# A change to a kernel

A Trainium2 kernel in raw Bass. Each change is traced through the code before it is run; then its result is given, and at the end why.

## The kernel

This version passes the check below. Parts that the changes do not touch are left out, as marked.

~~~python
from contextlib import ExitStack
import concourse.bass as bass
from concourse import mybir
P = 128
G = 5
SUP = G * P
HALF = SUP // 2
WIN = 32
R0 = 6
R1 = 6
MUL = 8
D = 4 * MUL
HID = 64
BLK = MUL * MUL
WN = 4 * BLK
PC = 5 * MUL
C110 = 3 ** -0.5
PEG = 3
GB = 8
GT = G - 1
JG = 4
# ... lines 22 to 24 left out
I32 = mybir.dt.int32
ALU = mybir.AluOpType
ACT = mybir.ActivationFunctionType
AX = mybir.AxisListType.X
def largest_divisor(n, most):
    return max(k for k in range(1, most + 1) if n % k == 0)
def gnn_two_layers(nc, x, src_t, src_pe, dst_flat, dst_t, ew_t, sh_t, ft, w1_2, b1_2, w2_2, si_mat, iota,
                   rows, ident, stacked, b2_2, marks, out):
    N = x.shape[0]
    S = src_t.shape[0]
    T = S * G
    NP = largest_divisor(N, 125)
    J = N // NP
    GR = J // JG
    GU = largest_divisor(GR, 5)
    CH = GR // GU
    SPP = largest_divisor(S, 125)
    SK = S // SPP
    NWIN = -(-N // WIN)
    AW = NWIN * WIN + WIN
    NC = -(-N // (GB * P))
# ... lines 46 to 51 stand in the diff
        return b + (r - k) // ring, (r - k) % ring
    with ExitStack() as ctx:
        def sb(name, shape, dt=F32):
            return ctx.enter_context(nc.sbuf_tensor(name, shape, dt))
        def psum(name, shape):
            return ctx.enter_context(nc.psum_tensor(name, shape, F32))
        def sem(name):
            return ctx.enter_context(nc.semaphore(name))
        def sems(name, ring):
            return [sem(f"{name}{r}") for r in range(ring)]
        h0_dram = nc.dram_tensor("h0_table", [N, D], F32).ap()
        h1_dram = nc.dram_tensor("h1_table", [N, D], F32).ap()
        base_dram = nc.dram_tensor("base_table", [S], I32).ap()
        key_dram = nc.dram_tensor("key_table", [S, 1, P], F32).ap()
        span_dram = nc.dram_tensor("span_table", [S], I32).ap()
        w_ps = psum("w_ps", [P, 2, 3, 512])
        hp_ps = psum("hp_ps", [P, 512])
# ... lines 69 to 74 left out
        fold_ps = w_ps[:].rearrange("p q k n -> p (q k) n")
        total0_ps = [fold_ps[0:D, PEG + q, 0:WIN] for q in range(2)]
        hidden_ps = [w_ps[:, q, 2, 0:HALF] for q in range(2)]
        iota_ps, rows_ps = hp_ps[:, 0:WIN], hp_ps[:, WIN:WIN + GB]
        acc = sb("acc", [D, AW])
        x_sb = sb("x_sb", [NP, J * D])
        big = sb("big", [P, max(J * D, KD)])
# ... lines 82 to 91 stand in the diff
        base_bc = sb("base_bc", [P, S], I32)
        least, most = sb("least", [SPP, SK]), sb("most", [SPP, SK])
        least_i, span_i = sb("least_i", [SPP, SK], I32), sb("span_i", [SPP, SK], I32)
        iota_sb = sb("iota_sb", [P, WIN])
        rows_sb = sb("rows_sb", [P, GB])
# ... lines 97 to 108 left out
        idx = sb("idx", [P, R0, G], I32)
# ... lines 110 to 122 left out
        parts = stage_flat[:, 0:3 * KD // 2].bitcast(BF16).rearrange("p (t c b d) -> p t c b d", t=3, c=NC, b=GB)
        flat_parts = parts.rearrange("p t c b d -> p t (c b d)")
        table = big[:, 0:KD]
        table_halves = [slice(0, KD // 2), slice(KD // 2, KD)]
        pick = [prod[:, t].rearrange("p g i c -> p (g i c)")[:, 0:GB * P // 2].bitcast(BF16).rearrange(
            "p (b e) -> p b e", b=GB) for t in range(PEG)]
# ... lines 129 to 134 stand in the diff
            sem(n) for n in ("x_in", "dst_in", "dstt_in", "const_in", "part_in"))
        key_cut, key_out, consts_ready = sem("key_cut"), sem("key_out"), sem("consts_ready")
        reduced, table_ready, tab_out, tab_in, rel_ready = (
            sem(n) for n in ("reduced", "table_ready", "tab_out", "tab_in", "rel_ready"))
        cleared, ones_set = sem("cleared"), sem("ones_set")
        w2_scaled, bias_step, bias_ready = sem("w2_scaled"), sem("bias_step"), sem("bias_ready")
        norm_step, var_step, var_ready, std_ready, h_ready, h_out = (
            sem(n) for n in ("norm_step", "var_step", "var_ready", "std_ready", "h_ready", "h_out"))
        act_staged, pool_staged, folded, added = ([sem(f"{n}{layer}") for layer in (0, 1)] for n in (
            "act_staged", "pool_staged", "folded", "added"))
        res_out = sem("res_out")
        si_scaled, feat_staged, turned, turned_copied, si_done, si_added = (
            sem(n) for n in ("si_scaled", "feat_staged", "turned", "turned_copied", "si_done", "si_added"))
        idx0_in, z0_in, ew_in = (sems(n, R0) for n in ("idx0_in", "z0_in", "ew_in"))
        msg0_ready, sum0_ready, acc0_done = sem("msg0_ready"), sem("sum0_ready"), sem("acc0_done")
        keys_in = [sem(f"keys_in{r}") for r in range(PEG)]
        table_padded, table_in, split_act, split_dve = (
# ... lines 152 to 165 stand in the diff
                for r in range(ring):
                    body(b, r, None)
            for s in range(full * ring, S + lag):
                body(s // ring, s % ring, s)
        def groups(eng, body):
            for k in range(GU):
                body(k, k, True, 0)
            if GR > GU:
                with eng.Fori(1, GR // GU) as g:
                    for k in range(GU):
                        body(g * GU + k, k, False, g)
        assert JG * D == P and G == 5 and 4 * WN == 1024
        def stage_columns(op, n, k, js, staged):
            for j in js:
                col = acc[:, 0:N].rearrange("r (p j) -> r j p", p=NP)[:, bass.ds(n * JG + j, 1), :]
                last = op(stage[j * D:(j + 1) * D, k:k + 1], col)
            last.then_inc(staged, 1)
        span_ready = sem("span_ready")
        wide_free, wide_in, wide_z = ([sem(f"{n}{layer}") for layer in (0, 1)] for n in ("wide_free", "wide_in", "wide_z"))
        wide_step, wide_hot, wide_sum = ([sem(f"{n}{layer}") for layer in (0, 1)] for n in ("wide_step", "wide_hot", "wide_sum"))
        wide_added = [sem("wide_added0"), sem("wide_added1")]
        wide_partial, wide_reduced = sem("wide_partial"), sem("wide_reduced")
        def if_wide(eng):
            eng.wait_ge(span_ready, 1)
            return eng.If(eng.value_load(span_max[0:1, 0:1], min_val=0, max_val=N - 1) >= WIN)
        block = ctx.enter_context(nc.Block())
        @block.sync
# ... lines 193 to 199 stand in the diff
                           (w2_sb, w2_2), (si_raw, si_mat), (b2_sb, b2_2), (marks_sb, marks)):
                sp.dma_start(to[:], of).then_inc(const_in, 16)
            def store_features(turn, dram):
                for c in range(CH):
                    sp.wait_ge(h_ready, turn * CH + c + 1)
                    cols = slice(c * J // CH * D, (c + 1) * J // CH * D)
                    sp.dma_start(dram.rearrange("(p j) d -> p (j d)", p=NP)[:, cols], big[0:NP, cols]).then_inc(h_out, 16)
# ... lines 207 to 224 stand in the diff
                sp.dma_start(base_dram.rearrange("(p k) -> p k", p=SPP), least_i[:]).then_inc(tab_out, 16)
                sp.dma_start(span_dram.rearrange("(p k) -> p k", p=SPP), span_i[:]).then_inc(tab_out, 16)
                load_piece(2)
                sp.wait_ge(tab_out, 32)
                sp.dma_start(base_row[:], base_dram.rearrange("(a s) -> a s", a=1)).then_inc(tab_in, 16)
                sp.dma_start(span_row[:], span_dram.rearrange("(a s) -> a s", a=1)).then_inc(tab_in, 16)
                sp.dma_start(base_bc[:], base_dram.rearrange("(a s) -> a s", a=1).to_broadcast([P, S])
                             ).then_inc(tab_in, 16)
                load_piece(3)
            def load_keys(n, r, s):
                if s is None or s >= PEG:
                    sp.wait_ge(pick_ready, n - PEG + 1)
                    sp.nop(nofuse=True)
                sp.dma_start(key[:, r % PEG, :], key_dram[n].to_broadcast([P, P])).then_inc(keys_in[r % PEG], 16)
            def load0(b, r, s):
                n = b * R0 + r
                if s is None or s >= R0:
                    sp.wait_ge(z0_in[r], b * 16 * GT)
                    sp.nop(nofuse=True)
                    sp.wait_ge(msg0_ready, n - R0 + 1)
                    sp.nop(nofuse=True)
                sp.dma_start(idx[:, r, :], src_t[n]).then_inc(idx0_in[r], 16)
# ... lines 247 to 256 left out
            def wide_loads(layer, loads):
                with if_wide(sp):
                    with sp.Fori(0, S) as n:
                        sp.wait_ge(wide_free[layer], n + 1)
                        for to, of in loads:
                            sp.dma_start(to, of[n]).then_inc(wide_in[layer], 16)
                    sp.wait_ge(wide_free[layer], S + 1)
            wide_loads(0, [(idx[:, 0, :], src_t), (ew_sb[:, 0, :], ew_t)])
            store_features(1, h1_dram)
            def load1(b, r, s):
                n = b * R1 + r
# ... lines 268 to 292 stand in the diff
                    if s is None or s >= ring:
# ... lines 294 to 300 stand in the diff
                return gather
            pool.wait_ge(ones_set, 2)
# ... lines 303 to 309 stand in the diff
                        pool.wait_ge(wide_in[layer], (n + 1) * 16 * loads)
                        pool.nop(nofuse=True)
                        for u in range(G):
                            pool.indirect_dma_start(
                                z[:, 0, u, :], None, rows,
                                bass.IndirectOffsetOnAxis(ap=idx[:, 0, u:u + 1], axis=0)).then_inc(wide_z[layer], 16)
            wide_gathers(0, h0_dram, 2)
            def pool_stages(layer):
                pool.wait_ge((acc0_done, acc1_done)[layer], S)
                with if_wide(pool):
                    pool.wait_ge(wide_free[layer], S + 1)
                def stage_share(n, k, first, g):
                    if not first:
                        pool.wait_ge(folded[layer], n - GU + 1)
                        pool.nop(nofuse=True)
                    stage_columns(pool.tensor_copy, n, k, (3,), pool_staged[layer])
# ... lines 326 to 335 stand in the diff
        def _(act):
            act.wait_ge(var_ready, 1)
            nc.scalar.activation(st_std[:], st_eps[:], ACT.Sqrt).then_inc(std_ready, 1)
            act.wait_ge(const_in, 16 * 10)
            nc.scalar.activation(si_sb[:], si_raw[:], ACT.Copy, scale=MUL ** -0.5).then_inc(si_scaled, 1)
            for t, n in ((w2_sb, MUL), (b2_sb, 2 * MUL)):
                cols = t[:].rearrange("p (i c) -> p i c", i=n)[:, :, 0:MUL]
                nc.scalar.activation(cols, cols, ACT.Copy, scale=C110).then_inc(w2_scaled, 1)
            nc.scalar.activation(iota_ps, iota_sb[:], ACT.Copy).then_inc(consts_ready, 1)
            nc.scalar.activation(rows_ps, rows_sb[:], ACT.Copy).then_inc(consts_ready, 1)
            act.wait_ge(table_in, 16 * (4 + (N % P > 0)))
            for t in range(2):
                for h, half in enumerate(table_halves):
                    if t > 0:
                        act.wait_ge(split_dve, h + 1)
                    nc.scalar.activation(flat_parts[:, t, half], table[:, half], ACT.Copy).then_inc(split_act, 1)
            def weigh(b, r, s):
                n = b * R0 + r
                act.wait_ge(ew_in[r], (b + 1) * 16)
                act.wait_ge(z0_in[r], (b + 1) * 16 * GT)
                for u in range(G):
                    if u == GT:
                        act.wait_ge(selected, n + 1)
                    last = nc.scalar.activation(z[:, r, u, :], z[:, r, u, :], ACT.Copy, scale=ew_sb[:, r, u:u + 1])
                last.then_inc(msg0_ready, 1)
# ... lines 361 to 364 left out
            def act_stages(staged, folded):
                def stage_share(n, k, first, g):
                    if not first:
                        act.wait_ge(folded, n - GU + 1)
# ... lines 369 to 374 left out
            def stage_feat(n, k, first, g):
                if k == 0:
                    act.wait_ge(h_ready, g + CH + 1)
                    if not first:
                        act.nop(nofuse=True)
                if not first:
                    act.wait_ge(turned, n - GU + 1)
                    act.nop(nofuse=True)
                nc.scalar.activation(feat[0:NP, k], big[0:NP, bass.ds(n * JG * D, JG * D)], ACT.Copy
                                     ).then_inc(feat_staged, 1)
            def copy_turned(n, k):
                act.wait_ge(turned, n + 1)
                nc.scalar.activation(stage[:, k], fold_ps[:, k, 0:NP], ACT.Copy
                                     ).then_inc(turned_copied, 1)
            def si_copies(n, k, first, g):
                stage_feat(n, k, first, g)
                if not first or k >= 1:
                    copy_turned(n - 1, (k - 1) % GU)
            groups(act, si_copies)
# ... lines 394 to 401 stand in the diff
            def relu(b, r, s):
                n = b * R1 + r
                if s is None or s < S:
                    if s == 0:
                        act.wait_ge(ones_set, 2)
                    act.wait_ge(hidpre_ready, n + 1)
                    if s is None or s >= 2:
# ... lines 409 to 412 left out
                bv, v = before(b, r, R1, 1)
                if s is None or s >= 2:
                    act.wait_ge(hot1_ready, n - 1)
                for u in range(G):
# ... lines 417 to 430 stand in the diff
                    act.wait_ge(hidpre_ready, n + S + 1)
                    act.nop(nofuse=True)
                    relu_hidden(0).then_inc(hid_ready, 1)
                    act.wait_ge(wide_z[1], (n + 1) * 16 * G)
                    act.nop(nofuse=True)
                    act.wait_ge(wide_in[1], (n + 1) * 48)
                    act.nop(nofuse=True)
# ... lines 438 to 441 left out
        def _(pe):
            def sum0(b, r, s):
# ... lines 444 to 447 left out
                if s is None or s < S:
                    pe.wait_ge(pick_ready, n + 1)
                    if s is None or s >= PEG:
                        pe.wait_ge(selected, n - PEG + 1)
                    for blk in range(GB):
                        for t in range(3):
                            mm = pe.matmul(fold_ps[:, k, 0:NC * D], pick[k][:, blk, :], parts[:, t, :, blk, :],
                                           start=(blk == 0 and t == 0), stop=(blk == GB - 1 and t == 2))
                    mm.then_inc(picked, 1)
                if s is None or s >= 4:
# ... lines 458 to 461 left out
                    for u in range(G):
                        mm = pe.matmul(total0_ps[v % 2], z[:, v, u, :], onehot[:, v, u, :],
# ... lines 464 to 474 left out
            def wide_sums0(turn):
                for u in range(G):
                    mm = pe.matmul(total0_ps[0], z[:, 0, u, :], onehot[:, 0, u, :],
# ... lines 478 to 510 left out
            def weights(q):
                for k, cols in enumerate((2 * WN, 2 * WN, WN)):
                    rows = slice(32 * k, 32 * k + 3)
                    pe.matmul(w_ps[:, q, k, 0:cols], ones_sb[rows, :], b2_rows[rows, 0:cols], start=True, stop=False)
                for j in range(2):
                    for k in range(2):
                        half = slice(k * HID, (k + 1) * HID)
                        pe.matmul(w_ps[:, q, k, j * WN:(j + 1) * WN], hid[half, q, j * P:(j + 1) * P], w2_sb[half, :],
                                  start=False, stop=(j == 1))
                for k in range(2):
                    half = slice(k * HID, (k + 1) * HID)
                    mm = pe.matmul(w_ps[half, q, 2, 0:WN], hid[half, q, 2 * P:HALF], w2_sb[half, :], start=False, stop=True)
                return mm
            def window_sums(r, v):
                quarter = MUL * PC // 4
                def columns(u):
                    return prod[:, v, u].rearrange("p i c -> p (i c)")
# ... lines 528 to 534 left out
                for k in range(4):
                    cols = slice(k * quarter, (k + 1) * quarter)
                    mm = pe.matmul(sums_ps[part(k), cols], onehot[:, r, G - 1, :], columns(G - 1)[:, cols],
# ... lines 538 to 542 left out
            def edge_layer(b, r, s):
                n = b * R1 + r
                q = r % 2
                if s == 0:
                    pe.wait_ge(si_added, GR)
                    pe.wait_ge(bias_ready, 1)
                if s is None or 2 <= s <= S + 1:
                    pe.wait_ge(wts_used, n - 1)
                elif s >= S + 2:
                    pe.wait_ge(acc1_done, n - 5)
# ... lines 553 to 565 stand in the diff
                    pe.wait_ge(sum1_reduced, n - 3)
                    total = fold_sums(q, q)
                if s is None or s < S:
# ... lines 569 to 575 stand in the diff
                hidden(0, 0).then_inc(hidpre_ready, 1)
                pe.wait_ge(hid_ready, n + S + 1)
                pe.nop(nofuse=True)
                weights(0).then_inc(wts_ready, 1)
            def wide_sums1(turn):
                window_sums(0, 0).then_inc(wide_partial, 1)
                pe.wait_ge(wide_reduced, turn + 1)
                pe.nop(nofuse=True)
                return fold_sums(0, 0)
            wide_sums(1, wide_weights, wide_sums1)
            folds(1)
        @block.vector
# ... lines 588 to 605 stand in the diff
                nc.vector.tensor_tensor(columns(squares), columns(big), columns(big), ALU.mult).then_inc(norm_step, 1)
            def normalise(turn, step):
                dve.wait_ge(norm_step, step)
                nc.vector.tensor_reduce(st_var[:], view(squares), AX, ALU.add).then_inc(var_step, 1)
                dve.wait_ge(var_step, turn * 2 + 1)
                nc.vector.tensor_scalar(st_eps[:], st_var[:], 1.0 / D, EPS, ALU.mult, ALU.add).then_inc(var_ready, 1)
# ... lines 612 to 614 left out
                for c in range(CH):
                    cols = slice(c * J // CH, (c + 1) * J // CH)
                    nc.vector.scalar_tensor_tensor(
                        view(big)[:, cols], view(big)[:, cols], 0.0,
                        st_inv[:, cols].unsqueeze(2).to_broadcast([NP, J // CH, D]),
                        ALU.max, ALU.mult).then_inc(h_ready, 1)
            dve.wait_ge(part_in, 16)
# ... lines 622 to 631 stand in the diff
            nc.vector.tensor_copy(least_i[:], least[:]).then_inc(table_ready, 1)
            nc.vector.tensor_tensor(span_i[:], most[:], least[:], ALU.subtract).then_inc(table_ready, 1)
            dve.wait_ge(dstt_in, 16)
            dve.wait_ge(tab_in, 48)
            nc.vector.tensor_tensor(rel_sb[:].rearrange("p (s g) -> p s g", g=G),
                                    rel_sb[:].bitcast(I32).rearrange("p (s g) -> p s g", g=G),
                                    base_bc[:].unsqueeze(2).to_broadcast([P, S, G]),
                                    ALU.subtract).then_inc(rel_ready, 1)
            nc.vector.tensor_reduce(span_max[:], span_row[:], AX, ALU.max).then_inc(span_ready, 1)
            dve.wait_ge(rel_ready, 1)
            dve.wait_ge(const_in, 16 * 10)
            for t in range(2):
                for h, half in enumerate(table_halves):
                    dve.wait_ge(split_act, t * 2 + h + 1)
                    rest = flat_parts[:, 2, half] if t else table[:, half]
# ... lines 647 to 649 left out
            first, second = b2_rest[:, 0], b2_rest[:, 1]
            nc.vector.tensor_copy(b2_rows[:], b2_sb[:]).then_inc(bias_step, 1)
            dve.wait_ge(bias_step, 1)
            nc.vector.tensor_tensor(first, b2_sb[:], b2_rows[:], ALU.subtract).then_inc(bias_step, 1)
            dve.wait_ge(bias_step, 2)
            nc.vector.tensor_copy(b2_rows[:], first).then_inc(bias_step, 1)
            dve.wait_ge(bias_step, 3)
            nc.vector.tensor_tensor(second, first, b2_rows[:], ALU.subtract).then_inc(bias_step, 1)
# ... lines 658 to 671 left out
            def take_sums(n, s, base, done, total_ps):
                if s is None or s >= 1:
                    dve.wait_ge(done, n)
                at = acc[:, bass.ds(base, WIN)]
# ... lines 676 to 684 left out
            def select_group(n, b, r):
                k = r % PEG
                done = n * 3
# ... lines 688 to 701 left out
            def layer0(b, r, s):
# ... lines 703 to 707 left out
                if s is None or 3 <= s <= S + 2:
                    bv, v = before(b, r, R0, 3)
# ... lines 710 to 718 left out
            def wide_supertiles(layer, before, last_add, total_ps, between=lambda turn: None):
                free, stepped, hot, summed = wide_free[layer], wide_step[layer], wide_hot[layer], wide_sum[layer]
                added = wide_added[layer]
                with if_wide(dve):
# ... lines 723 to 725 left out
                    with dve.Fori(0, S) as n:
# ... lines 727 to 732 left out
                        nc.vector.tensor_tensor(wide_dst[:], rel, base_bc[:, bass.ds(n, 1)].to_broadcast([P, G]),
                                                ALU.add).then_inc(stepped, 1)
                        dve.wait_ge(stepped, n * 3 + 2)
                        nc.vector.tensor_tensor(wide_dst[:], wide_dst[:], wide_near[:], ALU.add).then_inc(stepped, 1)
                        dve.wait_ge(stepped, n * 3 + 3)
                        dve.nop(nofuse=True)
                        with dve.Fori(0, NWIN) as w:
                            turn = n * NWIN + w
                            nc.vector.tensor_tensor(
                                onehot[:, 0], iota_sb[:].unsqueeze(1).to_broadcast([P, G, WIN]),
                                wide_dst[:].unsqueeze(2).to_broadcast([P, G, WIN]), ALU.is_equal).then_inc(hot, 1)
# ... lines 744 to 746 left out
                            nc.vector.tensor_scalar(wide_dst[:], wide_dst[:], float(-WIN), None, ALU.add
                                                    ).then_inc(added, 1)
                            at = acc[:, bass.ds(w * WIN, WIN)]
                            nc.vector.tensor_tensor(at, at, total_ps, ALU.add).then_inc(added, 1)
                            dve.wait_ge(added, turn * 2 + 2)
                            dve.nop(nofuse=True)
                        dve.engine_nop().then_inc(free, 1)
            def wide_messages0(n):
                dve.wait_ge(wide_in[0], (n + 1) * 32)
# ... lines 756 to 776 stand in the diff
            def reduce_sums(k):
                nc.vector.tensor_reduce(reduced_sb[:, k, :, 0],
                                        sums_i[:, :, 0:2 * MUL].rearrange("p i (b o) -> p o i b", b=2),
                                        mybir.AxisListType.XY, ALU.add)
# ... lines 781 to 787 stand in the diff
                cf = coef[:, q].rearrange("p g i c -> p (g i) c")
                pr = prod[:, v].rearrange("p g i c -> p (g i) c")
                z_g = z[:, r].rearrange("p g (i c) -> p g i c", c=4)
                z_s = z[:, r].rearrange("p g (i c) -> p (g i) c", c=4)[:, :, 0:1]
                sh1 = sh_sb[:, r, :, 1:4]
                nc.vector.tensor_tensor(vsh[:], z_g[:, :, :, 1:4], sh1.unsqueeze(2).to_broadcast([P, G, MUL, 3]),
                                        ALU.mult).then_inc(prod_step, 1)
                step(1)
                nc.vector.tensor_reduce(cf[:, :, 0], vsh[:].rearrange("p g i m -> p (g i) m"), AX, ALU.add
                                        ).then_inc(prod_step, 1)
                dve.wait_ge(wts_ready, ready)
                nc.vector.tensor_tensor(p011[:].rearrange("p g i o -> p (g i) o"), wts[:, :, 2 * MUL:3 * MUL],
                                        z_s.to_broadcast([P, G * MUL, MUL]), ALU.mult).then_inc(prod_step, 1)
                take()
                dve.wait_ge(coef_ready, n + 1)
                nc.vector.tensor_tensor(pr[:, :, 2 * MUL:PC].rearrange("p e (m o) -> p e m o", m=3),
                                        wts[:, :, 3 * MUL:4 * MUL].unsqueeze(2).to_broadcast([P, G * MUL, 3, MUL]),
                                        cf[:, :, 2:5].unsqueeze(3).to_broadcast([P, G * MUL, 3, MUL]), ALU.mult)
                step(2)
                nc.vector.tensor_tensor(pr[:, :, 0:2 * MUL].rearrange("p e (b o) -> p e b o", b=2),
# ... lines 808 to 813 stand in the diff
                reduce()
                step(4)
# ... lines 816 to 826 stand in the diff
                        take_sums(n - 4, None if s is None else s - 4, base, acc1_done, total1_ps[q])
                def reduce():
# ... lines 829 to 852 stand in the diff
    from concourse.bass_utils import run_bass_kernel_spmd
    a = {k: np.ascontiguousarray(v) for k, v in inputs.items()}
    N, E = a["x"].shape[0], a["src"].shape[0]
    S = E // SUP
    assert S * SUP == E
# ... lines 858 to 900 left out
~~~

## The check

Each version is built for the chip and then run in the instruction-level simulator with its race detector on. The run must end, and the outputs must be finite and agree with the reference within bounds. A version can fail by a data race, a semaphore race, a deadlock, NaN or inf, wrong values, a read of memory that it has not written, or a refusal by the build. The simulator fills memory that was never written with NaN and refuses most reads of bytes that still belong to an earlier tile. The race detector takes semaphore waits and drains, with what follows from them, as order. Queue order serves between TensorE's matmuls and transposes, except in the row-tile case below; on another engine it does not order a compute instruction's write after an earlier compute instruction's read, whatever the distance. It also counts as data races, when nothing orders them, two engines on one PSUM bank and 32-partition quadrant, reads included; two matmuls from different row tiles of one tiling mode into one bank and quadrant; and two Pool instructions in which different Q7 cores both read or both write the same 16 partitions, the cores being counted from each operand's start partition. A wait on an engine's compute instruction covers its earlier compute instructions. Most reads of SBUF or PSUM bytes last written under another tensor's name are refused, padding included.

## Change 1, to the kernel above

~~~diff
--- before.py
+++ after.py
@@ -46,6 +46,12 @@
     KD = NC * GB * D
     assert NC * D <= 512
     assert J % JG == 0 and S // R0 >= 2 and GU >= 2
+    def on_pe(r):
+        return r % 2 == 0
+    def nth(b, r, k=0):
+        return (b - 1) * (R1 // 2) + (r + k) // 2
+    def arrivals(b, r):
+        return 16 * (G + b * (GT if on_pe(r) else G))
     def uses(r):
         return S // R0 + (1 if r < S % R0 else 0)
     def before(b, r, ring, k):
@@ -82,10 +88,10 @@
         st_sum, st_neg, st_var = (sb(n, [NP, J]) for n in ("st_sum", "st_neg", "st_var"))
         st_eps, st_std, st_inv = (sb(n, [NP, J]) for n in ("st_eps", "st_std", "st_inv"))
         stage_flat = sb("stage", [P, max(GU * NP, 3 * KD // 2)])
-        squares = sb("squares", [NP, J * D])
+        squares = sb("squares", [P, J * D])
         stage = stage_flat[:, 0:GU * NP].rearrange("p (k n) -> p k n", k=GU)
         feat = sb("feat", [P, max(GU, PEG), JG * D])
-        dst_sb = sb("dst_sb", [SPP, SK * SUP], I32)
+        dst_sb = sb("dst_sb", [P, SK * SUP], I32)
         rel_sb = sb("rel_sb", [P, T])
         base_row, span_row = sb("base_row", [1, S], I32), sb("span_row", [1, S], I32)
         span_max = sb("span_max", [1, 1], I32)
@@ -129,6 +135,12 @@
         group_prod = prod[:, 0].rearrange("p g i c -> p (g i c)")[:, GB * P // 2:GB * P // 2 + NC * D].rearrange(
             "p (c d) -> p c d", d=D)
         key = feat
+        picked_ps = hp_ps[:, 0:NC * D]
+        pick1 = [squares[:, t * GB * P // 2:(t + 1) * GB * P // 2].bitcast(BF16).rearrange("p (b e) -> p b e", b=GB)
+                 for t in range(PEG)]
+        key1 = dst_sb[:, 0:PEG * P].bitcast(F32).rearrange("p (t e) -> p t e", t=PEG)
+        group1_id, group1_hot = sb("group1_id", [P, 1], I32), sb("group1_hot", [P, NC], F32)
+        group1_prod = squares[:, PEG * GB * P // 2:PEG * GB * P // 2 + NC * D].rearrange("p (c d) -> p c d", d=D)
         key_part, key_low = sb("key_part", [SPP, SK * P], I32), sb("key_low", [SPP, SK * P])
         group_id, group_hot = sb("group_id", [P, 1], I32), sb("group_hot", [P, NC])
         x_in, dst_in, dstt_in, const_in, part_in = (
@@ -152,14 +164,18 @@
             sem(n) for n in ("table_padded", "table_in", "split_act", "split_dve"))
         pick_ready, picked, group_step, selected = (
             sem(n) for n in ("pick_ready", "picked", "group_step", "selected"))
+        keys1_in = [sem(f"keys1_in{t}") for t in range(PEG)]
+        table1_in, split1_act, split1_dve = sem("table1_in"), sem("split1_act"), sem("split1_dve")
+        pick1_ready, picked1, group1_step, selected1 = (
+            sem(n) for n in ("pick1_ready", "picked1", "group1_step", "selected1"))
         idx1_in, z1_in, sh_in, ft_in = (sems(n, R1) for n in ("idx1_in", "z1_in", "sh_in", "ft_in"))
         hidpre_ready, hid_ready, wts_ready, wts_used = (
             sem(n) for n in ("hidpre_ready", "hid_ready", "wts_ready", "wts_used"))
         coef_ready, hot1_ready, near_ready = (sem(n) for n in ("coef_ready", "hot1_ready", "near_ready"))
         prod_step, msg1_ready, sum1_ready, sum1_reduced, acc1_done = (
             sem(n) for n in ("prod_step", "msg1_ready", "sum1_ready", "sum1_reduced", "acc1_done"))
-        def supertiles(eng, ring, body, lag=0):
-            full = S // ring
+        def supertiles(eng, ring, body, lag=0, written_out=0):
+            full = S // ring - written_out
             for s in range(ring):
                 body(0, s, s)
             with eng.Fori(1, full) as b:
@@ -193,7 +209,7 @@
         def _(sp):
             sp.dma_start(x_sb[:], x.rearrange("(p j) d -> p (j d)", p=NP)).then_inc(x_in, 16)
             sp.dma_start(key_part[:], src_pe.rearrange("(p k) e -> p (k e)", p=SPP)).then_inc(part_in, 16)
-            sp.dma_start(dst_sb[:],
+            sp.dma_start(dst_sb[0:SPP],
                          dst_flat.rearrange("(p e) -> p e", p=SPP)).then_inc(dst_in, 16)
             sp.dma_start(rel_sb[:].bitcast(I32), dst_t).then_inc(dstt_in, 16)
             for to, of in ((iota_sb, iota), (rows_sb, rows), (id_sb, ident), (stacked_sb, stacked), (w1_sb, w1_2), (b1_sb, b1_2),
@@ -207,18 +223,21 @@
             sp.wait_ge(key_cut, 2)
             sp.dma_start(key_dram.rearrange("(p k) a e -> p (k a e)", p=SPP), key_low[:]).then_inc(key_out, 16)
             store_features(0, h0_dram)
+            def load_blocks(rows, first, last):
+                return sp.dma_start(table[:, first * D:last * D].rearrange("a (k d) -> a k d", d=D),
+                                    rows[first * P:last * P].rearrange("(k a) d -> a k d", a=P))
+            def load_last_block(rows):
+                whole = N // P
+                return sp.dma_start(table[0:N - whole * P, whole * D:(whole + 1) * D], rows[whole * P:N])
             def load_tables():
                 whole = N // P
                 cuts = [q * whole // 4 for q in range(5)]
                 def load_piece(q):
-                    sp.dma_start(table[:, cuts[q] * D:cuts[q + 1] * D].rearrange("a (k d) -> a k d", d=D),
-                                 h0_dram[cuts[q] * P:cuts[q + 1] * P].rearrange("(k a) d -> a k d", a=P)
-                                 ).then_inc(table_in, 16)
+                    load_blocks(h0_dram, cuts[q], cuts[q + 1]).then_inc(table_in, 16)
                 sp.wait_ge(h_out, 16 * CH)
                 sp.wait_ge(table_padded, 1)
                 if whole * P < N:
-                    sp.dma_start(table[0:N - whole * P, whole * D:(whole + 1) * D], h0_dram[whole * P:N]
-                                 ).then_inc(table_in, 16)
+                    load_last_block(h0_dram).then_inc(table_in, 16)
                 load_piece(0)
                 load_piece(1)
                 sp.wait_ge(table_ready, 2)
@@ -268,25 +287,40 @@
                 if s is not None and s < R1:
                     sp.wait_ge(z0_in[r], uses(r) * 16 * GT)
                 else:
-                    sp.wait_ge(z1_in[r], b * 16 * G)
+                    sp.wait_ge(z1_in[r], arrivals(b - 1, r))
+                    sp.nop(nofuse=True)
+                    sp.wait_ge(msg1_ready, n - R1 + 1)
+                    sp.nop(nofuse=True)
                 sp.dma_start(idx[:, r, :], src_t[n]).then_inc(idx1_in[r], 16)
                 if s is None or s >= R1:
                     sp.wait_ge(hidpre_ready, n - R1 + 1)
                 sp.dma_start(ft_sb[:, r, :], ft[n]).then_inc(ft_in[r], 16)
-                if s is None or s >= R1:
-                    sp.wait_ge(msg1_ready, n - R1 + 1)
                 sp.dma_start(sh_sb[:, r].rearrange("p g c -> p (g c)"), sh_t[n]).then_inc(sh_in[r], 16)
-            supertiles(sp, R1, load1)
+                if s == R1 - 1:
+                    sp.wait_ge(feat_staged, GR)
+                    sp.wait_ge(h_out, 32 * CH)
+                    load_blocks(h1_dram, 0, N // P).then_inc(table1_in, 16)
+                    if N % P:
+                        load_last_block(h1_dram).then_inc(table1_in, 16)
+                    for k in range(PEG):
+                        sp.dma_start(key1[:, k, :], key_dram[R1 + 2 * k].to_broadcast([P, P])).then_inc(keys1_in[k], 16)
+                if on_pe(r) and (s is None or R1 <= s < S - R1):
+                    sp.wait_ge(pick1_ready, nth(b, r) + 1)
+                    sp.nop(nofuse=True)
+                    sp.dma_start(key1[:, r // 2, :], key_dram[n + R1].to_broadcast([P, P])).then_inc(keys1_in[r // 2], 16)
+            supertiles(sp, R1, load1, written_out=1)
             wide_loads(1, [(idx[:, 0, :], src_t), (ft_sb[:, 0, :], ft), (sh_sb[:, 0].rearrange("p g c -> p (g c)"), sh_t)])
-            sp.wait_ge(added[1], GR)
-            sp.dma_start(out.rearrange("(p j) d -> p (j d)", p=NP), x_sb[:]).then_inc(res_out, 16)
-            sp.wait_ge(res_out, 16)
+            for c in range(CH):
+                cols = slice(c * GU * JG * D, (c + 1) * GU * JG * D)
+                sp.wait_ge(added[1], (c + 1) * GU)
+                sp.dma_start(out.rearrange("(p j) d -> p (j d)", p=NP)[:, cols], x_sb[:, cols]).then_inc(res_out, 16)
+            sp.wait_ge(res_out, 16 * CH)
         @block.gpsimd
         def _(pool):
             pool.memset(acc[:], 0.0).then_inc(cleared, 1)
             pool.memset(one_sb[:], 1.0).then_inc(ones_set, 1)
             pool.memset(ones_sb[:], 1.0).then_inc(ones_set, 1)
-            def gathers(ring, rows, idx_in, z_in, used, tiles):
+            def gathers(ring, rows, idx_in, z_in, used, tiles_of):
                 def gather(b, r, s):
                     n = b * ring + r
                     pool.wait_ge(idx_in[r], (b + 1) * 16)
@@ -294,7 +328,7 @@
                         pool.nop(nofuse=True)
                         pool.wait_ge(used, n - ring + 1)
                     pool.nop(nofuse=True)
-                    for u in range(tiles):
+                    for u in range(tiles_of(r, s)):
                         pool.indirect_dma_start(
                             z[:, r, u, :], None, rows,
                             bass.IndirectOffsetOnAxis(ap=idx[:, r, u:u + 1], axis=0)).then_inc(z_in[r], 16)
@@ -303,7 +337,7 @@
             pool.nop(nofuse=True)
             pool.wait_ge(h_out, 16 * CH)
             pool.memset(table[:, N // P * D:KD], 0.0).then_inc(table_padded, 1)
-            supertiles(pool, R0, gathers(R0, h0_dram, idx0_in, z0_in, sum0_ready, GT))
+            supertiles(pool, R0, gathers(R0, h0_dram, idx0_in, z0_in, sum0_ready, lambda r, s: GT))
             def wide_gathers(layer, rows, loads):
                 with if_wide(pool):
                     with pool.Fori(0, S) as n:
@@ -326,10 +360,11 @@
                 groups(pool, stage_share)
             pool_stages(0)
             pool.wait_ge(folded[0], GR)
-            pool.memset(acc[:], 0.0).then_inc(cleared, 1)
             pool.wait_ge(h_out, 32 * CH)
             pool.nop(nofuse=True)
-            supertiles(pool, R1, gathers(R1, h1_dram, idx1_in, z1_in, msg1_ready, G))
+            def tiles1(r, s):
+                return GT if on_pe(r) and (s is None or s >= R1) else G
+            supertiles(pool, R1, gathers(R1, h1_dram, idx1_in, z1_in, msg1_ready, tiles1), written_out=1)
             wide_gathers(1, h1_dram, 3)
             pool_stages(1)
         @block.scalar
@@ -394,8 +429,10 @@
             copy_turned(GR - 1, GU - 1)
             def relu_hidden(q):
                 return nc.scalar.activation(hid[:, q], hidden_ps[q], ACT.Relu, bias=b1_sb[:])
-            def scale_rows(n, r, q):
+            def scale_rows(n, r, q, before_last=lambda: None):
                 for u in range(G):
+                    if u == GT:
+                        before_last()
                     last = nc.scalar.activation(coef[:, q, u, :, 1:5], z[:, r, u, :].rearrange("p (i c) -> p i c", c=4),
                                                 ACT.Copy, scale=sh_sb[:, r, u, 0:1])
                 last.then_inc(coef_ready, 1)
@@ -417,14 +454,24 @@
                     last = nc.scalar.activation(near[:, u, :], iota_sb[:], ACT.Abs, scale=-1.0,
                                                 bias=rel_sb[:, bass.ds((n - 1) * G + u, 1)])
                 last.then_inc(near_ready, 1)
-                act.wait_ge(z1_in[v], (bv + 1) * 16 * G)
+                act.wait_ge(z1_in[v], arrivals(bv, v))
                 act.wait_ge(sh_in[v], (bv + 1) * 16)
                 if s is None or s >= 3:
                     act.wait_ge(wts_used, n - 2)
-                scale_rows(n - 1, v, v % 2)
+                def row_selected():
+                    if on_pe(v) and (s is None or s > R1):
+                        act.wait_ge(selected1, nth(bv, v) + 1)
+                scale_rows(n - 1, v, v % 2, row_selected)
                 act.wait_ge(near_ready, n)
                 nc.scalar.activation(onehot[:, v], near[:], ACT.Relu, scale=-1.0, bias=one_sb[:]).then_inc(hot1_ready, 1)
-            supertiles(act, R1, relu, lag=1)
+                if s == 1:
+                    act.wait_ge(table1_in, 16 * (1 + (N % P > 0)))
+                if s in (1, 2):
+                    for h, half in enumerate(table_halves):
+                        if s == 2:
+                            act.wait_ge(split1_dve, h + 1)
+                        nc.scalar.activation(flat_parts[:, s - 1, half], table[:, half], ACT.Copy).then_inc(split1_act, 1)
+            supertiles(act, R1, relu, lag=1, written_out=1)
             act.wait_ge(acc1_done, S)
             with if_wide(act):
                 with act.Fori(0, S) as n:
@@ -553,13 +600,35 @@
                 if s is None or s < S:
                     pe.wait_ge(ft_in[r], (b + 1) * 16)
                     hidden(r, q).then_inc(hidpre_ready, 1)
-                if s is None or 3 <= s <= S + 2:
+                def half_gather():
+                    ahead = 2 if on_pe(r) else 3
+                    i, t = nth(b, r, ahead), (r + ahead) // 2 % PEG
+                    if s == 3:
+                        pe.wait_ge(split1_dve, 4)
+                    if not on_pe(r):
+                        pe.wait_ge(pick1_ready, i + 1)
+                        if s is None or s > 3:
+                            pe.wait_ge(group1_step, i * 3)
+                    for blk in range(GB // 2, GB) if on_pe(r) else range(GB // 2):
+                        for p in range(3):
+                            mm = pe.matmul(picked_ps, pick1[t][:, blk, :], parts[:, p, :, blk, :],
+                                           start=(blk == 0 and p == 0), stop=(blk == GB - 1 and p == 2))
+                    if on_pe(r):
+                        mm.then_inc(picked1, 1)
+                def edge_sums():
                     v = (r - 3) % R1
                     pe.wait_ge(msg1_ready, n - 2)
                     pe.wait_ge(hot1_ready, n - 2)
                     if s is None or s >= 4:
                         pe.wait_ge(sum1_reduced, n - 3)
                     window_sums(v, v % 3).then_inc(sum1_ready, 1)
+                gathers_half = s is None or R1 <= s + (2 if on_pe(r) else 3) < S
+                if gathers_half and s != 3:
+                    half_gather()
+                if s is None or 3 <= s <= S + 2:
+                    edge_sums()
+                if gathers_half and s == 3:
+                    half_gather()
                 if s is None or s < S:
                     pe.wait_ge(hid_ready, n + 1)
                 if s is None or s >= 4:
@@ -569,7 +638,7 @@
                     weights(q).then_inc(wts_ready, 1)
                 else:
                     total.then_inc(wts_ready, 1)
-            supertiles(pe, R1, edge_layer, lag=4)
+            supertiles(pe, R1, edge_layer, lag=4, written_out=1)
             def wide_weights(n):
                 pe.wait_ge(wide_in[1], (n + 1) * 48)
                 pe.nop(nofuse=True)
@@ -588,18 +657,18 @@
         def _(dve):
             def view(t):
                 return t[0:NP, 0:J * D].rearrange("p (j d) -> p j d", d=D)
-            def centre(first, count, step, ready, at):
+            def centre(of, first, count, step, ready, at):
                 def columns(t):
                     return view(t)[:, bass.ds(first, count), :]
                 def column_stats(t):
                     return t[:, bass.ds(first, count)]
                 dve.wait_ge(ready, at)
-                nc.vector.tensor_reduce(column_stats(st_sum), columns(x_sb), AX, ALU.add).then_inc(norm_step, 1)
+                nc.vector.tensor_reduce(column_stats(st_sum), columns(of), AX, ALU.add).then_inc(norm_step, 1)
                 dve.wait_ge(norm_step, step + 1)
                 nc.vector.tensor_scalar(column_stats(st_neg), column_stats(st_sum), -1.0 / D, None, ALU.mult
                                         ).then_inc(norm_step, 1)
                 dve.wait_ge(norm_step, step + 2)
-                nc.vector.tensor_tensor(columns(big), columns(x_sb),
+                nc.vector.tensor_tensor(columns(big), columns(of),
                                         column_stats(st_neg).unsqueeze(2).to_broadcast([NP, count, D]),
                                         ALU.add).then_inc(norm_step, 1)
                 dve.wait_ge(norm_step, step + 3)
@@ -622,10 +691,10 @@
             nc.vector.tensor_scalar(key_part[:], key_part[:], GB * P - 1, None, ALU.bitwise_and).then_inc(key_cut, 1)
             dve.wait_ge(key_cut, 1)
             nc.vector.tensor_copy(key_low[:], key_part[:]).then_inc(key_cut, 1)
-            centre(0, J, 0, x_in, 16)
+            centre(x_sb, 0, J, 0, x_in, 16)
             normalise(0, 4)
             dve.wait_ge(dst_in, 16)
-            dst_s = dst_sb[:].rearrange("p (k e) -> p k e", k=SK)
+            dst_s = dst_sb[0:SPP].rearrange("p (k e) -> p k e", k=SK)
             nc.vector.tensor_reduce(least[:], dst_s, AX, ALU.min).then_inc(reduced, 1)
             nc.vector.tensor_reduce(most[:], dst_s, AX, ALU.max).then_inc(reduced, 1)
             dve.wait_ge(reduced, 2)
@@ -756,21 +825,21 @@
                 nc.vector.tensor_tensor(z[:, 0], z[:, 0], ew_sb[:, 0].unsqueeze(2).to_broadcast([P, G, D]),
                                         ALU.mult)
             wide_supertiles(0, wide_messages0, acc0_done, total0_ps[0])
-            def group_columns(n):
-                return x_sb[:, bass.ds(n * JG * D, JG * D)]
-            def add_folded(layer, n, k):
+            def group_columns(t, n):
+                return t[0:NP, bass.ds(n * JG * D, JG * D)]
+            def add_folded(layer, to, n, k):
                 dve.wait_ge(folded[layer], n + 1)
-                nc.vector.tensor_tensor(group_columns(n), group_columns(n), fold_ps[0:NP, k, 0:JG * D],
+                nc.vector.tensor_tensor(group_columns(to, n), group_columns(x_sb, n), fold_ps[0:NP, k, 0:JG * D],
                                         ALU.add).then_inc(added[layer], 1)
             def add0(n, k, first, g):
-                add_folded(0, n, k)
+                add_folded(0, squares, n, k)
                 if k == GU - 1:
-                    centre(g * (GU * JG), GU * JG, g * 4 + 4, added[0], n + 1)
+                    centre(squares, g * (GU * JG), GU * JG, g * 4 + 4, added[0], n + 1)
             groups(dve, add0)
             normalise(1, 4 * (1 + CH))
             def add_si(n, k, first, g):
                 dve.wait_ge(si_done, n + 1)
-                nc.vector.tensor_tensor(group_columns(n), group_columns(n), fold_ps[0:NP, k, P:P + JG * D],
+                nc.vector.tensor_tensor(group_columns(x_sb, n), group_columns(x_sb, n), fold_ps[0:NP, k, P:P + JG * D],
                                         ALU.add).then_inc(si_added, 1)
             groups(dve, add_si)
             STEPS = 4
@@ -781,7 +850,7 @@
                 return nc.vector.tensor_reduce(reduced_sb[:, k, :, 1:4].rearrange("p o m -> p m o"),
                                                sums_i[:, :, 2 * MUL:PC].rearrange("p i (m o) -> p m o i", m=3),
                                                AX, ALU.add)
-            def products(n, r, q, v, ready, take, reduce):
+            def products(n, r, q, v, ready, take, gathered, reduce):
                 def step(i):
                     dve.wait_ge(prod_step, n * STEPS + i)
                 wts = w_ps[:, q].rearrange("p k n -> p (k n)")[:, 0:G * WN].rearrange("p (e c) -> p e c", c=4 * MUL)
@@ -808,6 +877,7 @@
                                         wts[:, :, 0:2 * MUL].rearrange("p e (b o) -> p e b o", b=2),
                                         cf[:, :, 0:2].unsqueeze(3).to_broadcast([P, G * MUL, 2, MUL]), ALU.mult
                                         ).then_inc(wts_used, 1)
+                gathered()
                 step(3)
                 nc.vector.tensor_reduce(t011[:], p011[:].rearrange("p g i o -> p g o i"), AX, ALU.add
                                         ).then_inc(prod_step, 1)
@@ -816,11 +886,33 @@
                 nc.vector.tensor_tensor(tail[:, v].rearrange("p g (m o) -> p g m o", m=3),
                                         t011[:].unsqueeze(2).to_broadcast([P, G, 3, MUL]),
                                         sh1.unsqueeze(3).to_broadcast([P, G, 3, MUL]), ALU.mult).then_inc(msg1_ready, 1)
+            def make_pick1(b, r, s):
+                t = r // 2
+                dve.wait_ge(keys1_in[t], (b + 1) * 16)
+                if s is None or s >= R1:
+                    dve.wait_ge(picked1, nth(b, r) + 1)
+                nc.vector.tensor_tensor(pick1[t], rows_sb[:].unsqueeze(2).to_broadcast([P, GB, P]),
+                                        key1[:, t].unsqueeze(1).to_broadcast([P, GB, P]), ALU.is_equal
+                                        ).then_inc(pick1_ready, 1)
+            def select_group1(b, r):
+                i, v, done = nth(b, r, 3), (r + 3) % R1, nth(b, r, 3) * 3
+                dve.wait_ge(idx1_in[v], (b + (r + 3) // R1 + 1) * 16)
+                nc.vector.tensor_scalar(group1_id[:], idx[:, v, GT:G], (GB * P).bit_length() - 1, None,
+                                        ALU.logical_shift_right).then_inc(group1_step, 1)
+                dve.wait_ge(group1_step, done + 1)
+                nc.vector.tensor_tensor(group1_hot[:], iota_sb[:, 0:NC], group1_id[:].to_broadcast([P, NC]),
+                                        ALU.is_equal).then_inc(group1_step, 1)
+                dve.wait_ge(picked1, i + 1)
+                dve.wait_ge(group1_step, done + 2)
+                by_group = picked_ps.rearrange("p (c d) -> p c d", d=D)
+                nc.vector.tensor_tensor(group1_prod, by_group, group1_hot[:].unsqueeze(2).to_broadcast([P, NC, D]), ALU.mult
+                                        ).then_inc(group1_step, 1)
+                dve.wait_ge(group1_step, done + 3)
+                nc.vector.tensor_reduce(z[:, v, GT, :], group1_prod.rearrange("p c d -> p d c"), AX, ALU.add
+                                        ).then_inc(selected1, 1)
             def layer1(b, r, s):
                 n = b * R1 + r
                 q = r % 2
-                if s == 4:
-                    dve.wait_ge(cleared, 2)
                 base = first_column(n - 4) if s is None or s >= 4 else None
                 def take():
                     if base is not None:
@@ -829,24 +921,37 @@
                     if s is None or 2 <= s <= S + 1:
                         dve.wait_ge(sum1_ready, n - 1)
                         reduce_sums(q).then_inc(sum1_reduced, 1)
+                def gathered():
+                    if on_pe(r) and (s is None or s < S - R1):
+                        make_pick1(b, r, s)
+                    if not on_pe(r) and (s is None or R1 <= s + 3 < S):
+                        select_group1(b, r)
+                if s in (2, 3):
+                    for h, half in enumerate(table_halves):
+                        dve.wait_ge(split1_act, (s - 2) * 2 + h + 1)
+                        rest = flat_parts[:, 2, half] if s == 3 else table[:, half]
+                        nc.vector.tensor_tensor(rest, table[:, half], flat_parts[:, s - 2, half], ALU.subtract
+                                                ).then_inc(split1_dve, 1)
                 if s is None or s < S:
-                    dve.wait_ge(z1_in[r], (b + 1) * 16 * G)
+                    dve.wait_ge(z1_in[r], arrivals(b, r))
+                    if on_pe(r) and (s is None or s >= R1):
+                        dve.wait_ge(selected1, nth(b, r) + 1)
                     dve.wait_ge(sh_in[r], (b + 1) * 16)
-                    products(n, r, q, r % 3, n + 1, take, reduce)
+                    products(n, r, q, r % 3, n + 1, take, gathered, reduce)
                 else:
                     dve.wait_ge(wts_ready, n + 1)
                     take()
                     reduce()
-            supertiles(dve, R1, layer1, lag=4)
+            supertiles(dve, R1, layer1, lag=4, written_out=1)
             def wide_messages1(n):
                 dve.wait_ge(wide_in[1], (n + 1) * 48)
-                products(n + S, 0, 0, 0, n + S + 5, lambda: None, lambda: None)
+                products(n + S, 0, 0, 0, n + S + 5, lambda: None, lambda: None, lambda: None)
             def wide_reduce(turn):
                 dve.wait_ge(wide_partial, turn + 1)
                 dve.nop(nofuse=True)
                 reduce_sums(0).then_inc(wide_reduced, 1)
             wide_supertiles(1, wide_messages1, acc1_done, total1_ps[0], wide_reduce)
-            groups(dve, lambda n, k, first, g: add_folded(1, n, k))
+            groups(dve, lambda n, k, first, g: add_folded(1, x_sb, n, k))
 def kernel(**inputs):
     import numpy as np
     import concourse.bacc as bacc
~~~

### Trace

1. The hunks in order.
- Helpers `on_pe`, `nth`, `arrivals`: even/odd slots, gather indices, `z1_in` targets.
- `squares` and `dst_sb` widen to P partitions.
- New views: `picked_ps` on `hp_ps`, `pick1` and `group1_prod` in `squares`, `key1` in `dst_sb`; new `group1_id`, `group1_hot`.
- Ten new semaphores; `supertiles` gets `written_out`.
- SP: `load_blocks`/`load_last_block` factored out; `load1` reordered, with h1 table and key loads; output stored in CH pieces.
- Pool: the second `acc` memset goes; even slots gather GT tiles after the first ring.
- ACT: `row_selected`, split copies at s=1,2.
- PE: `half_gather`, `edge_sums`.
- DVE: `centre(of, ...)`, `add_folded` with a target, `make_pick1`, `select_group1`, splits at s=2,3, and no `cleared` wait.

2. Does removing the memset count layer 0 twice? `add_folded(0, squares, n, k)` now writes x+acc0 to `squares` and leaves `x_sb` as x. `add_si` gives x+si in `x_sb`. The last add puts in the fold of `acc`, which holds layer 0 plus layer 1. The sum is x+acc0+si+acc1, as before, and h1 comes from x+acc0.

3. The removed `cleared` wait also kept layer 1's `acc` writes behind the staging reads. DVE waits `folded[0]` up to GR in `add0`. PE folds follow both engines' staging, so those reads are complete. Any other wait for `cleared` ≥ 2 in omitted lines cannot be seen.

4. `squares` as source and destination: `centre` reads it for the sum, waits, reads it for `big`, waits `step + 3`, then writes big·big. Each `add0` group is announced by `added[0]` before `centre`. The in-place `add_si` write to `x_sb` follows waits on `added[0]`, which cover the earlier reads. The old value is never overwritten early.

5. Space: a partition widening costs no bytes per partition. `pick1` takes 3·512=1536 words and `group1_prod` NC·D more. This needs J·D at least that large. N is not printed; for N=10000, J·D=2560 against 1536+320=1856. `key1` takes 384 of at least 640 words. The extra tensors are tiny.

6. `written_out=1`: full=S//6−1, so the loop's largest n is 6·full−1, and n+6 stays below S. All prefetches in the dynamic body are in range. The tail bodies have a numeric s and test `s < S - R1`, `s + 2 < S` or `s + 3 < S`. Initial keys are for 6, 8, 10, and S≥12 is asserted.

7. Indices. DVE s=0 makes pick 0 (supertile 6, t=0), s=2 pick 1, s=4 pick 2. PE s=3: i=−3+3=0, t=0; s=4: i=0, t=0; s=5 and s=6: i=1, t=1; s=7 and s=8: i=2, t=2. `select_group1` at s=3: i=0, v=0, `idx1_in[0]`≥32, the second load. At s=6 `make_pick1` needs `picked1`≥1, given at PE s=4. All match.

8. Do the DVE key waits lock at s=0? It waits `keys1_in[0]`≥16, from SP s=5. SP for s<6 waits only on `z0_in`, then `feat_staged` GR and `h_out` 32·CH, all earlier work. No loop forms. At s=6 SP reloads `key1[0]` after `pick1_ready`≥1, so the old key has been read.

9. Table: `load_blocks(h1_dram, ...)` overwrites `big` after ACT's feature reads and both stores. The padding is no longer zeroed for layer 1. Could it be NaN? Rows 0..NP−1 hold finite h1 data; the other rows and any remaining columns hold the earlier table or its zero memset, reduced by the split. All are finite, and `pick1` and `group1_hot` multiply them by zero. Nothing unwritten is read.

10. Split: ACT s=1 copies part 0 after `table1_in`. DVE s=2 waits 1,2 and subtracts in place; ACT s=2 waits `split1_dve` 1,2 and copies part 1; DVE s=3 waits 3,4 and writes part 2. These bytes alias `stage`. ACT s=1 has waited `hidpre_ready`≥2, which covers PE's earlier reads of `stage`. The order holds.

11. Startup deadlock? PE s=3 waits `split1_dve` 4, given by DVE s=3. DVE must finish s=2, which needs `sum1_ready` 1 and `coef_ready` 3. PE s=3 runs `hidden` and `edge_sums()` before this `half_gather`, so the first comes and ACT s=3 can give the second. That special order closes it.

12. Steady state, n odd: DVE n waits `picked1` from PE n+1. PE n+1 needs `wts_used`≥n, given through DVE n−1, and its gather precedes `edge_sums`. `gathered()` follows DVE's own `wts_used` increment. PE n's first half waits `group1_step` i·3, from DVE n−2, which needed PE n−1. Progress is always possible. For s=3, PE s=4 needs only `wts_used` 3.

13. PSUM: DVE reads `picked_ps` between PE's second half and the next first half, which waits `group1_step` i·3; the third increment is that read. The accumulation spans two steps, so another `start=True` in this bank would clear its bits on the same quadrants, as the Trainium skill's PSUM page states. Printed layer 1 matmuls write `w_ps` or `sums_ps`; `total1_ps` is defined in omitted lines. Its gating by `wts_ready` fits the weight banks, but this is not proved.

14. DVE same-engine hazards. Writing `z[:, v, GT]` for n+3 replaces n−3's row: ACT's read is covered by `coef_ready`, and DVE's reads by later `prod_step` waits. `group1_prod` is overwritten two steps after its reduce; step(4) waits a later DVE increment, covering that reduce. `group1_id` and `group1_hot` readers are covered by the `group1_step` waits. Each small write is thus ordered.

15. Consumers: ACT s=7 has v=0, bv=1 and waits `selected1`≥1; DVE s=6 waits the same. The increment is at DVE s=3. For r=0, ACT's v=5 is odd and needs none.

16. `idx` reuse: DVE now reads `idx[:, v, GT:G]`. SP's reload waits both `z1_in` arrivals(b−1) and `msg1_ready` n−5, which follows that read. Counts: first use 5·16=80, the next even use 64 more, and arrivals(1,0)=16·9=144. The increments are ordered behind the waits on earlier values.

17. Output: piece c waits (c+1)·GU adds and covers GU·JG·D columns; CH pieces give J·D, and the final wait is 16·CH. Wide calls pass the additional no-op argument in the right position. The new Vector engine ops have at most one PSUM input.

18. No failure was met. The riskiest access is the two-step accumulation in `hp_ps` beside DVE's read; `pe.wait_ge(group1_step, i * 3)` closes it, subject to the unseen `total1_ps`. The startup cycle is closed by running `edge_sums()` first at s=3. The forecast is a pass.

Verdict before the run: it passes the check (chance of passing: 80 in 100).

### Result

The version passed the check.

## Why change 1 passed

A near version deadlocked:

~~~text
DeadlockException: Deadlock detected!
simulate(): machine quiescent with 10 timeline(s) still parked — deadlock:
  Core 0: PE waits for DVE, DVE waits for PE.
  The program has branches, so an instruction said to be still to come may never run.
  Core 0: PE is stuck at I-3438 (EventSemaphore, just before kernel.py:615): split1_dve (Sem176) is 2 and must be >= 4. DVE I-5301 (TensorTensor, kernel.py:927) would add 1, but comes 3 instructions after I-5296, where DVE is stuck; 1 more instruction would add to it.
[cut]
~~~

From that version to this one:

~~~diff
--- before.py
+++ after.py
@@ -601,8 +601,7 @@
                     pe.wait_ge(ft_in[r], (b + 1) * 16)
                     hidden(r, q).then_inc(hidpre_ready, 1)
-                ahead = 2 if on_pe(r) else 3
-                if s is None or R1 <= s + ahead < S:
+                def half_gather():
+                    ahead = 2 if on_pe(r) else 3
                     i, t = nth(b, r, ahead), (r + ahead) // 2 % PEG
-                    blocks = range(GB // 2, GB) if on_pe(r) else range(GB // 2)
                     if s == 3:
                         pe.wait_ge(split1_dve, 4)
@@ -611,5 +610,5 @@
                         if s is None or s > 3:
                             pe.wait_ge(group1_step, i * 3)
-                    for blk in blocks:
+                    for blk in range(GB // 2, GB) if on_pe(r) else range(GB // 2):
                         for p in range(3):
                             mm = pe.matmul(picked_ps, pick1[t][:, blk, :], parts[:, p, :, blk, :],
@@ -617,5 +616,5 @@
                     if on_pe(r):
                         mm.then_inc(picked1, 1)
-                if s is None or 3 <= s <= S + 2:
+                def edge_sums():
                     v = (r - 3) % R1
                     pe.wait_ge(msg1_ready, n - 2)
@@ -624,4 +623,11 @@
                         pe.wait_ge(sum1_reduced, n - 3)
                     window_sums(v, v % 3).then_inc(sum1_ready, 1)
+                gathers_half = s is None or R1 <= s + (2 if on_pe(r) else 3) < S
+                if gathers_half and s != 3:
+                    half_gather()
+                if s is None or 3 <= s <= S + 2:
+                    edge_sums()
+                if gathers_half and s == 3:
+                    half_gather()
                 if s is None or s < S:
                     pe.wait_ge(hid_ready, n + 1)
~~~

The tightest place is supertile 3, where the first `half_gather()` on PE must wait for the finished table split: `pe.wait_ge(split1_dve, 4)`. DVE adds increments 3 and 4 only at its own s=3. To get there it must finish s=2, whose `reduce` runs `dve.wait_ge(sum1_ready, n - 1)`, that is 1. The first `sum1_ready` comes from `window_sums` in PE's s=3. At s=3 the passing code skips the early call (`if gathers_half and s != 3`), runs `edge_sums()`, and only then takes `if gathers_half and s == 3`. The third `coef_ready` that DVE s=2 also needs comes from ACT s=3, after the fourth `hidpre_ready`, which PE sends earlier still.

The near version placed the gather before the sums for every s. Its message shows PE stuck with `split1_dve (Sem176) is 2 and must be >= 4`: DVE had made its two s=2 subtractions. DVE is stuck at I-5296, 3 instructions before I-5301, which would add 1. The message does not name the semaphore there; it is likely `sum1_ready`, the increment behind PE's own wait.

The deciding rule comes from the code: an increment placed after a wait in one engine's stream cannot help to satisfy that wait. From s=4 on the table wait is absent, so gathering first is safe from this cycle.

On a chip. No chip run of this version is shown, and a pass in the simulator leaves that open.

The trace in hindsight. Step 11 decided it: it ran the s=3 startup, named `sum1_ready` 1 and `coef_ready` 3, and closed the cycle by the order of `edge_sums()`. The near version's deadlock fits it. Step 12 has one false count: "PE s=4 needs only `wts_used` 3"; before its gather PE also waits `ft_in[4]` at 16, and at s=3 `hid_ready` at 4. Neither closes a cycle. Step 13 rested on the left-out `total1_ps` and step 3 partly on left-out waits for `cleared`; the pass settles both for the simulator only. Step 18 named the `hp_ps` accumulation as riskiest, though the s=3 order was the place that broke nearby.

To carry over. When a software-pipelined loop gains a one-time wait for another engine's setup, run the first trips by hand and check that every increment that engine needs from the waiting engine to reach the setup stands before the wait in the waiting engine's own stream.
